# A change to a kernel

A Trainium2 kernel in raw Bass. Each change is traced through the code before it is run; then its result is given, and at the end why.

## The inputs

From the reference program:

~~~python
kernel_name = 'mk_sandwich_d1_jaxref_r8_0aab4e'
~~~

The reference program's inputs, by name, type and shape:

~~~text
L0_attn_input_states: float32 [4, 512, 512]
L0_attn_in_proj_w: float32 [18560, 512]
L0_attn_conv_w: float32 [10240, 1, 4]
L0_attn_conv_b: float32 [10240]
L0_attn_dt_bias: float32 [128]
L0_attn_A_log: float32 [128]
L0_attn_D: float32 [128]
L0_attn_norm_w: float32 [8192]
L0_attn_out_w: float32 [512, 8192]
L0_ffn_gate_w: float32 [8, 512]
L0_ffn_base_w: float32 [512, 512]
L0_ffn_base_b: float32 [512]
L0_ffn_lora_A: float32 [8, 16, 512]
L0_ffn_lora_B: float32 [8, 512, 16]
~~~

## The kernel

This version passes the check below. Parts that the changes do not touch are left out, as marked.

~~~python
from contextlib import ExitStack
import concourse.bass as bass
from concourse import mybir
F32 = mybir.dt.float32
F32R = mybir.dt.float32r
BF16 = mybir.dt.bfloat16
U32 = mybir.dt.uint32
ALU = mybir.AluOpType
ACT = mybir.ActivationFunctionType
P = 128
BATCH, SEQ, HID = 4, 512, 512
TOKENS = BATCH * SEQ
TILES = TOKENS // P
HEADS, HD, NS, GROUPS = 128, 64, 128, 8
HG = HEADS // GROUPS
HH = HG // 2
GW = HG * HD
HW = HH * HD
INTER = HEADS * HD
TAPS = 4
KT = HID // P
UT = 256
CU = UT // P
UNITS = TOKENS // UT
XC = GW // P
CT = XC + 2
GI = CU * 2
ITEMS = CT + GI
ORDER = [("tile", 0), ("tile", 1), ("tile", 2), ("tile", 3), ("tile", 4), ("gate", 0), ("tile", 5), ("tile", 6),
         ("gate", 1), ("tile", 7), ("tile", 8), ("tile", 9), ("gate", 2), ("gate", 3)]
AT_TILE = [ORDER.index(("tile", j)) for j in range(CT)]
AT_GATE = [ORDER.index(("gate", k)) for k in range(GI)]
NPRE = 4
# ... lines 34 to 40 stand in the diff
SCALING = 32.0 / 16.0
DT, WDL, EC, CUM, DD = range(NARR)
def phase_inputs(nc, a, dr):
    with ExitStack() as ctx:
        def sb(name, shape, dt=F32):
            return ctx.enter_context(nc.sbuf_tensor(name, shape, dt))
        def pb(name):
            return ctx.enter_context(nc.psum_tensor(name, [P, 512], F32))
        def sem(name):
            return ctx.enter_context(nc.semaphore(name))
# ... lines 51 to 85 left out
        x_in = [sem("i_x_in0"), sem("i_x_in1")]
        par_in = sem("i_par_in")
        xt_out = [sem("i_xt_out0"), sem("i_xt_out1")]
        zero_out = sem("i_zero_out")
        last_out = sem("i_last_out")
        consts = sem("i_consts")
        zeroed = sem("i_zeroed")
        stat = sem("i_stat")
        rstd_done = sem("i_rstd_done")
        var_eps = sem("i_var_eps")
        normed = sem("i_normed")
        turned = sem("i_turned")
        copied = sem("i_copied")
        hi_done = sem("i_hi_done")
        lo_done = sem("i_lo_done")
        dt_mm = sem("i_dt_mm")
        dt_raw = sem("i_dt_raw")
        v = sem("i_v")
        s = sem("i_s")
        cum_mm = sem("i_cum_mm")
        cum_t = sem("i_cum_t")
# ... lines 107 to 109 left out
        with nc.Block() as block:
            @block.sync
            def _(sp):
                sp.dma_start(wdt[:, :, :], a["wdt"]).then_inc(par_in, 16)
                for src, dst in ((a["dt_bias"], bias_b), (a["a_log"], alog_b), (a["d"], d_b)):
                    sp.dma_start(dst[:, :], src.partition_broadcast(P)).then_inc(par_in, 16)
                def load(t, i):
                    sp.dma_start(xin[:, i, :], x_v[bass.ds(t * P, P), :]).then_inc(x_in[i], 16)
                def store(n, i):
                    sp.wait_ge(lo_done, 2 * n + i + 1)
                    sp.dma_start(dr["xt"][bass.ds(n, 1), :, :, :, i * P:(i + 1) * P]
# ... lines 121 to 166 left out
            def _(dve):
# ... lines 168 to 170 left out
                with dve.Fori(0, TILES // 2) as n:
                    for i in range(2):
# ... lines 173 to 178 left out
                        dve.tensor_scalar(xn[:, i, :], xin[:, i, :], mv[:, i, 0:1], rstd[:, i, :],
                                          ALU.subtract, ALU.mult).then_inc(normed, 1)
# ... lines 181 to 192 left out
                dve.scalar_tensor_tensor(out=e[:, :], in0=z[:, :], scalar=-1.0, in1=z[:, :],
                                         op0=ALU.mult, op1=ALU.max).then_inc(v, 1)
# ... lines 195 to 221 left out
                for g in range(GROUPS):
                    part = slice(g * TILES, (g + 1) * TILES)
                    row = slice(g * HG, (g + 1) * HG)
                    dve.scalar_tensor_tensor(out=gt(dA)[:, part, :], in0=tok_of[:, part, DT, :], scalar=-1.0,
                                             in1=a_b[:, row].unsqueeze(1).broadcast_to([P, TILES, HG]),
                                             op0=ALU.mult, op1=ALU.mult)
# ... lines 228 to 237 left out
                dve.tensor_tensor(tok_of[:, :, WDL, :], gt(u), tok_of[:, :, DT, :], ALU.mult).then_inc(v, 1)
# ... lines 239 to 242 left out
            def _(act):
                with act.Fori(0, TILES // 2) as n:
                    for i in range(2):
                        act.wait_ge(turned, 2 * n + i + 1)
                        act.wait_ge(xt_out[i], 16 * n)
                        act.activation(xhl[:, i, 0, :, :].rearrange("p k t -> p (k t)"), pT[i][:, :],
                                       ACT.Copy).then_inc(hi_done, 1)
                act.wait_ge(v, 1)
                act.activation(e[:, :], e[:, :], ACT.Exp, scale=-1.0).then_inc(s, 1)
# ... lines 252 to 292 left out
def phase_mixer(nc, a, dr):
    with ExitStack() as ctx:
# ... lines 295 to 298 left out
        def sem(name):
            return ctx.enter_context(nc.semaphore(name))
        Wc = sb("Wc", [P, 2, CT, KT, P], F32R)
        Wg = sb("Wg", [P, 2, KT, GW], F32R)
        Wo = sb("Wo", [P, 2, XC, HID], F32R)
        raw = sb("raw", [P, 2, 512])
        params = sb("params", [P, GROUPS, PAR])
        par = sb("par", [P, PAR])
        xT = sb("xT", [P, 2, 2, KT, UT], F32R)
        hsT = sb("hsT", [P, 2, XC, UT])
        bcT = sb("bcT", [P, 2, 2, UT])
        pre = sb("pre", [P, NPRE, TAPS - 1 + UT])
        conv = sb("conv", [P, 2, UT])
        tails = sb("tails", [P, CT, TAPS - 1])
        zero3 = sb("zero3", [P, TAPS - 1])
# ... lines 314 to 317 left out
        S = sb("S", [P, STEPS, HH, P])
        state = sb("state", [P, GW])
        cdec = sb("cdec", [P, STEPS, HH])
        xtok = sb("xtok", [P, HW])
        xdt = sb("xdt", [P, HW])
        xw = sb("xw", [P, HW])
        xD = sb("xD", [P, HW])
        ya = sb("ya", [P, HW])
        yb = sb("yb", [P, HW])
        gg = sb("gg", [P, HW])
        sq = sb("sq", [P, HW], BF16)
        ss = sb("ss", [P, STEPS])
# ... lines 330 to 338 left out
        xt_in = [sem("xt_in0"), sem("xt_in1")]
        tok_in = [sem("tok_in0"), sem("tok_in1")]
        cum_in = [sem(f"cum_in{k}") for k in range(STEPS)]
        acc_in = [sem("acc_in0"), sem("acc_in1")]
        acc_out = [sem("acc_out0"), sem("acc_out1")]
        w_in = [sem("w_in0"), sem("w_in1")]
# ... lines 345 to 354 stand in the diff
            return 2 * ITEMS * q + ITEMS * s + i + 1
        def conv_n(q, s, j):
            return 2 * CT * q + CT * s + j + 1
        def pre_of(s, j):
            return (CT * s + j) % NPRE
        def chunk_n(q, s, c):
# ... lines 361 to 363 left out
        def earlier(unit, k=0):
            return k > 0 or unit[1] == 1 or not isinstance(unit[0], int) or unit[0] > 0
# ... lines 366 to 369 left out
        def inter_n(q, s, k):
            return 6 * q + STEPS * s + k - 1
        def state_n(q, s, k):
            return 6 * q + STEPS * s + k + 1
        def decay_n(q, s, k):
            return 4 * q + STEPS * s + k - 1
# ... lines 376 to 382 left out
        def slots(eng, body):
# ... lines 384 to 391 left out
                body((q, 1), (q + 1, 0), g, BATCH - 1, True)
            g = GROUPS - 1
            with eng.Fori(0, BATCH - 1) as v:
                q = v + g * BATCH
                body((q, 0), (q, 1), g, v, False)
                body((q, 1), (q + 1, 0), g, v, False)
# ... lines 398 to 418 stand in the diff
                                 ).then_inc(xt_in[s], 16)
                def load_tok(g, b, s):
                    sp.dma_start(tok[:, s, :, :, :].rearrange("p c a h -> p (c a h)"),
                                 dr["tok_f"][bass.ds(g * UNITS + 2 * b + s, 1)]
                                 .rearrange("o p n -> (o p) n")).then_inc(tok_in[s], 16)
                def load_cum(g, b, s, k):
                    row = g * TILES * HG + (b * 4 + 2 * s + k // 2) * HG + (k % 2) * HH
                    sp.dma_start(S[:, k, :, :].rearrange("p h i -> p (h i)"),
                                 dr["cum"][bass.ds(row, HH), :].rearrange("h i -> (h i)")
                                 .partition_broadcast(P)).then_inc(cum_in[k], 16)
                def load_acc(w, v, c):
# ... lines 430 to 432 left out
                    sp.dma_start(acc[:, c, :], dr["acc"][bass.ds(4 * v + 2 * s + c, 1)]
                                 .rearrange("o p n -> (o p) n")).then_inc(acc_in[c], 16)
                def store_acc(w, v, c):
                    q, s = w
                    sp.wait_ge(acc_ok, chunk_n(q, s, c))
                    sp.dma_start(dr["acc"][bass.ds(4 * v + 2 * s + c, 1)].rearrange("o p n -> (o p) n"),
                                 acc[:, c, :]).then_inc(acc_out[c], 16)
                def body(w, u, g, v, reload):
                    if w is None:
# ... lines 442 to 461 stand in the diff
                        load_xt(v + 1 if has_next else 0, s)
                    if u is not None:
                        if earlier(w):
                            sp.wait_ge(g_ok, step_n(q, s, -1))
                        load_tok(ug, ub, 1 - s)
                    for c in range(CU):
                        load_acc(w, v, c)
                    for k in range(STEPS):
# ... lines 470 to 484 stand in the diff
                    sp.wait_ge(acc_out[c], 16 * GROUPS * TILES // 2)
            @block.tensor
            def _(pe):
                def project(u, i, g, fresh):
                    q, s = u
                    if i == 0:
# ... lines 491 to 497 stand in the diff
                    n = 0
                    for k in range(KT):
                        for wl, xl in ((0, 0), (0, 1), (1, 0)):
                            if kind == "tile":
                                mm = pe.matmul(A[:, 0:UT], Wc[:, wl, j, k, :], xT[:, s, xl, k, :],
                                               start=(n == 0), stop=(n == 3 * KT - 1))
                            else:
                                half, c = j % 2, j // 2
                                mm = pe.matmul(A[:, :], xT[:, s, xl, k, c * P:(c + 1) * P],
                                               Wg[:, wl, k, half * HW:(half + 1) * HW],
                                               start=(n == 0), stop=(n == 3 * KT - 1))
                            n += 1
                    mm.then_inc(item, 1)
                def turn_x(w, k):
# ... lines 512 to 514 left out
                    if k == 1:
                        pe.wait_ge(silued, conv_n(q, s, CT - 1))
                    if earlier(w, k):
                        pe.wait_ge(x_copied, step_n(q, s, k - 1))
# ... lines 519 to 535 left out
                def scan(w, k):
                    q, s = w
                    pe.wait_ge(xdt_ok, step_n(q, s, k))
                    pe.wait_ge(s_ok, step_n(q, s, k))
                    if earlier(w, k):
                        pe.wait_ge(y_ok, step_n(q, s, k - 1))
# ... lines 542 to 545 left out
                    if has_inter(s, k):
                        pe.wait_ge(state_ok, state_n(q, s, k - 2))
                        half = (k % 2) * HW
                        pe.matmul(pI[:, :], bcT[:, s, 1, (k // 2) * P:(k // 2 + 1) * P],
                                  state[:, half:half + HW], start=True, stop=True).then_inc(inter, 1)
# ... lines 551 to 557 left out
                def turn_g(w, k):
                    q, s = w
                    pe.wait_ge(g_ok, step_n(q, s, k))
                    if earlier(w, k):
                        pe.wait_ge(g_lo, step_n(q, s, k - 1))
                    for j in range(4):
                        mm = pe.transpose(pG[:, j * P:(j + 1) * P], gg[:, j * P:(j + 1) * P], ident[:, :])
                    mm.then_inc(g_turned, 1)
# ... lines 566 to 572 stand in the diff
                    n = 0
                    for j in range(4):
                        for gl, wl in ((0, 0), (0, 1), (1, 0)):
                            mm = pe.matmul(pO[:, :], gT[:, gl, j, :], Wo[:, wl, (k % 2) * 4 + j, :],
                                           start=(k % 2 == 0 and n == 0), stop=(k % 2 == 1 and n == 11))
                            n += 1
                    mm.then_inc(o_mm, 1)
                def body(w, u, g, v, reload):
                    fresh = u is not None and u[1] == 0 and (w is None or reload)
                    ug = g if w is None else g + 1
                    def items(*which):
                        if u is not None:
                            for i in which:
                                project(u, i, ug, fresh)
                    if w is None:
                        items(*range(ITEMS))
# ... lines 589 to 610 left out
                    if u is not None:
                        score(u)
                        turn_x(u, 0)
                    items(12)
                    output(w, g, 3)
                    items(13)
                pe.wait_ge(consts, 4)
# ... lines 618 to 639 stand in the diff
                    act.wait_ge(item, item_n(q, s, i))
                    if kind == "gate":
                        half, c = j % 2, j // 2
                        if earlier(u):
                            act.wait_ge(g_ok, step_n(q, s, 2 * c + half) - STEPS)
                        act.activation(sgate[:, c, half * HW:(half + 1) * HW], pA[i % 2][:, :],
                                       ACT.Silu).then_inc(taken, 1)
                        return
                    n = 2 * CT * q + CT * s + j
                    if earlier(u, j // NPRE):
                        act.wait_ge(conved, n + 1 - NPRE)
                    act.activation(pre[:, pre_of(s, j), TAPS - 1:], pA[i % 2][:, 0:UT], ACT.Copy).then_inc(taken, 1)
                def silu(u, j):
# ... lines 653 to 655 left out
                    act.activation(out, conv[:, j % 2, :], ACT.Silu).then_inc(silued, 1)
                def copy_x(w, k):
                    q, s = w
                    act.wait_ge(turned, step_n(q, s, k))
                    if earlier(w, k):
                        act.wait_ge(xD_ok, step_n(q, s, k - 1))
                    act.activation(xtok[:, :], pX[:, :], ACT.Copy).then_inc(x_copied, 1)
                def relu(w, k):
# ... lines 664 to 667 left out
                    if has_inter(s, k) and has_state(s, k):
                        act.activation(cdec[:, k, :], S[:, k, :, P - 1], ACT.Copy).then_inc(cum_last, 1)
                        act.wait_ge(cum_last, decay_n(q, s, k))
                    for h in range(HH):
                        n = (k % 2) * HH + h
                        last = act.activation(S[:, k, h, :], S[:, k, h, :], ACT.Relu, scale=-1.0,
                                              bias=tok[:, s, k // 2, CUM, n:n + 1])
                    last.then_inc(relued, 1)
                def decay(w, k):
                    q, s = w
                    act.wait_ge(relued, step_n(q, s, k))
                    if has_inter(s, k) and has_state(s, k):
                        act.activation(cdec[:, k, :], cdec[:, k, :], ACT.Exp).then_inc(cdec_ok, 1)
                    act.activation(S[:, k, :, :], S[:, k, :, :], ACT.Exp, scale=-1.0).then_inc(exped, 1)
                def square(w, k):
                    q, s = w
                    act.wait_ge(g_ok, step_n(q, s, k))
                    act.activation(sq[:, :], gg[:, :], ACT.Square, scale=GW ** -0.5,
                                   accum_out=ss[:, k:k + 1]).then_inc(squared, 1)
                def hi(w, k):
                    q, s = w
                    act.wait_ge(g_turned, step_n(q, s, k))
                    if earlier(w, k):
                        act.wait_ge(o_mm, step_n(q, s, k - 1))
                    act.activation(gT[:, 0, :, :].rearrange("p j t -> p (j t)"), pG[:, :],
                                   ACT.Copy).then_inc(g_hi, 1)
                def body(w, u, g, v, reload):
                    def proj(*which):
                        if u is not None:
                            for i in which:
                                take(u, i)
                    def act_on(*which):
# ... lines 700 to 724 stand in the diff
                                act_on(*[j for kind, j in (ORDER[i],) if kind == "tile"])
                        for k in range(STEPS):
                            relu(u, k)
                        for k in range(STEPS):
# ... lines 729 to 770 stand in the diff
                    proj(11)
                    hi(w, 3)
                    square(w, 3)
# ... lines 774 to 807 stand in the diff
                    n = conv_n(q, s, j - 1)
                    tp = lambda x: par[:, j * (TAPS + 1) + x:j * (TAPS + 1) + x + 1]
                    dve.wait_ge(taken, item_n(q, s, AT_TILE[j]))
                    if earlier(u, j // 2):
                        dve.wait_ge(silued, conv_n(q, s, j - 2))
                    dve.tensor_copy(pre[:, r, 0:TAPS - 1],
                                    zero3[:, :] if s == 0 else tails[:, j, :]).then_inc(pre_ok, 1)
                    dve.tensor_scalar(conv[:, b, :], pre[:, r, TAPS - 1:], tp(TAPS - 1), tp(TAPS),
                                      ALU.mult, ALU.add).then_inc(tap, 1)
                    dve.wait_ge(pre_ok, n + 1)
                    for t in range(TAPS - 1):
                        dve.wait_ge(tap, (TAPS - 1) * n + t + 1)
                        ins = dve.scalar_tensor_tensor(out=conv[:, b, :], in0=pre[:, r, t:t + UT], scalar=tp(t),
                                                       in1=conv[:, b, :], op0=ALU.mult, op1=ALU.add)
                        if t < TAPS - 2:
                            ins.then_inc(tap, 1)
                        elif s == 0:
                            dve.tensor_copy(tails[:, j, :], pre[:, r, UT:UT + TAPS - 1]).then_inc(conved, 1)
                        else:
                            ins.then_inc(conved, 1)
                def mask_scores(w):
                    q, s = w
                    dve.wait_ge(bg, unit_n(q, s))
                    dve.tensor_tensor(Gm[:, :, :], pS[:, 0:CU * P].rearrange("p (c i) -> p c i", c=CU),
                                      mask[:, :].unsqueeze(1).broadcast_to([P, CU, P]), ALU.mult)
                    dve.tensor_copy(Bt[:, :, :].rearrange("p c n -> p (c n)"),
                                    pS[:, CU * P:2 * CU * P]).then_inc(bgc, 1)
                def scores(w, k):
# ... lines 836 to 838 left out
                    dve.wait_ge(exped, step_n(q, s, k))
                    dve.tensor_tensor(S[:, k, :, :], S[:, k, :, :],
                                      Gm[:, k // 2, :].unsqueeze(1).broadcast_to([P, HH, P]),
                                      ALU.mult).then_inc(s_ok, 1)
                def sums(w, k):
                    q, s = w
                    if earlier(w, k):
                        dve.wait_ge(g_ok, step_n(q, s, k - 1))
                    dve.wait_ge(xD_ok, step_n(q, s, k))
                    dve.wait_ge(intra, step_n(q, s, k))
                    ins = dve.tensor_tensor(ya[:, :], pY[:, :], xD[:, :], ALU.add)
                    if has_inter(s, k):
                        dve.wait_ge(inter, inter_n(q, s, k))
                        ins = dve.tensor_tensor(by_head(yb[:, :]), by_head(pI[:, :]),
                                                head_bc(tok_of(s, k, EC)), ALU.mult)
                    ins.then_inc(y_ok, 1)
                def update(w, k):
# ... lines 856 to 858 left out
                    half = slice((k % 2) * HW, (k % 2) * HW + HW)
                    dve.wait_ge(states, state_n(q, s, k))
                    if has_inter(s, k):
                        dve.wait_ge(decayed, decay_n(q, s, k))
                        dve.tensor_tensor(state[:, half], pS[:, :], state[:, half], ALU.add).then_inc(state_ok, 1)
                    else:
                        dve.tensor_copy(state[:, half], pS[:, :]).then_inc(state_ok, 1)
                def lo(w, k):
                    q, s = w
                    dve.wait_ge(g_hi, step_n(q, s, k))
                    dve.tensor_sub(gT[:, 1, :, :].rearrange("p j t -> p (j t)"), pG[:, :],
                                   gT[:, 0, :, :].rearrange("p j t -> p (j t)").bitcast(F32)).then_inc(g_lo, 1)
                def accumulate(w, c):
                    q, s = w
                    dve.wait_ge(o_mm, step_n(q, s, 2 * c + 1))
                    dve.wait_ge(r_ok, chunk_n(q, s, c))
                    dve.wait_ge(acc_in[c], 32 * q + 16 * s + 16)
                    dve.scalar_tensor_tensor(out=acc[:, c, :], in0=pO[:, :], scalar=rv[:, c:c + 1],
                                             in1=acc[:, c, :], op0=ALU.mult, op1=ALU.add).then_inc(acc_ok, 1)
                def body(w, u, g, v, reload):
                    def conv(*which):
# ... lines 880 to 897 stand in the diff
                        for k in range(STEPS):
                            scores(u, k)
                        return
                    if reload and w[1] == 1:
# ... lines 902 to 944 stand in the diff
                dve.wait_ge(par_in, 16)
                dve.tensor_copy(par[:, :], params[:, 0, :]).then_inc(par_ok, 1)
                dve.wait_ge(par_ok, 1)
                dve.wait_ge(consts, 4)
                slots(dve, body)
            @block.gpsimd
            def _(pool):
                def times(w, dst, k, arr):
                    return pool.tensor_tensor(by_head(dst[:, :]), by_head(xtok[:, :]),
                                              head_bc(tok_of(w[1], k, arr)), ALU.mult)
                def scale_x(w, k):
                    q, s = w
                    pool.wait_ge(x_copied, step_n(q, s, k))
                    if k == 0:
                        pool.wait_ge(tok_in[s], 16 * q + 16)
                    if earlier(w, k):
                        pool.wait_ge(intra, step_n(q, s, k - 1))
                    times(w, xdt, k, DT).then_inc(xdt_ok, 1)
                    if has_state(s, k):
                        if k > 0 or s == 1:
                            pool.wait_ge(states, state_n(q, s, k - 1))
                        elif earlier(w):
                            pool.wait_ge(states, 6 * q)
                        times(w, xw, k, WDL).then_inc(xw_ok, 1)
                    if earlier(w, k):
                        pool.wait_ge(y_ok, step_n(q, s, k - 1))
                    times(w, xD, k, DD).then_inc(xD_ok, 1)
                def gate(w, k):
                    q, s = w
                    pool.wait_ge(y_ok, step_n(q, s, k))
# ... lines 975 to 977 left out
                    if earlier(w, k):
                        pool.wait_ge(g_turned, step_n(q, s, k - 1))
                        pool.wait_ge(squared, step_n(q, s, k - 1))
                    pool.wait_ge(taken, item_n(q, s, AT_GATE[k]))
                    half = (k % 2) * HW
                    pool.tensor_tensor(gg[:, :], ya[:, :], sgate[:, k // 2, half:half + HW],
                                       ALU.mult).then_inc(g_ok, 1)
                def decay_state(w, k):
# ... lines 986 to 988 left out
                    half = slice((k % 2) * HW, (k % 2) * HW + HW)
                    pool.wait_ge(inter, inter_n(q, s, k))
                    pool.wait_ge(cdec_ok, decay_n(q, s, k))
                    pool.tensor_tensor(by_head(state[:, half]), by_head(state[:, half]),
                                       head_bc(cdec[:, k, :]), ALU.mult).then_inc(decayed, 1)
                def norm(w, c):
                    q, s = w
                    n = chunk_n(q, s, c - 1)
                    pool.wait_ge(squared, step_n(q, s, 2 * c + 1))
                    if earlier(w, c):
                        pool.wait_ge(acc_ok, n)
                    pool.tensor_tensor(rv[:, c:c + 1], ss[:, 2 * c:2 * c + 1], ss[:, 2 * c + 1:2 * c + 2],
                                       ALU.add).then_inc(ss_sum, 1)
                    pool.wait_ge(ss_sum, 2 * n + 1)
# ... lines 1003 to 1017 stand in the diff
                        scale_x(u, 0)
                    norm(w, 1)
                pool.memset(ident[:, :], 0.0).then_inc(consts, 1)
                pool.memset(mask[:, :], 1.0).then_inc(consts, 1)
                pool.wait_ge(consts, 3)
# ... lines 1023 to 1027 left out
def phase_experts(nc, a, dr, out):
    with ExitStack() as ctx:
# ... lines 1030 to 1033 left out
        def sem(name):
            return ctx.enter_context(nc.semaphore(name))
# ... lines 1036 to 1068 left out
        par_in = sem("f_par_in")
        pair_in = [sem("f_in0"), sem("f_in1")]
        pair_out = [sem("f_out0"), sem("f_out1")]
        (consts, v, var_ok, rsum, rstd_ok, xn_ok, turned, xT_ok, routed, gap_ok, ex_ok, low_ok, low_turned,
         lowT_ok, ffn, done) = (sem("f_" + n) for n in (
             "consts v var_ok rsum rstd_ok xn_ok turned xT_ok routed gap_ok ex_ok low_ok low_turned "
             "lowT_ok ffn done").split())
        by_expert = lambda t: t.rearrange("p (e r) -> p e r", e=E)
        with nc.Block() as block:
            @block.sync
            def _(sp):
# ... lines 1080 to 1083 left out
                def load(n, p):
                    for i in range(2):
                        t, j = 4 * n + 2 * p + i, 2 * p + i
                        sp.dma_start(y[:, j, :], dr["acc"][bass.ds(t, 1)]
                                     .rearrange("o p n -> (o p) n")).then_inc(pair_in[p], 16)
                        sp.dma_start(x[:, j, :], a["x"][bass.ds(t * P, P), :]).then_inc(pair_in[p], 16)
                def store(n, p):
                    for i in range(2):
                        t = 4 * n + 2 * p + i
                        sp.wait_ge(done, t + 1)
                        sp.dma_start(out[bass.ds(t * P, P), :], fo[:, i, :]).then_inc(pair_out[i], 16)
# ... lines 1095 to 1105 left out
            def _(pool):
# ... lines 1107 to 1113 left out
                with pool.Fori(0, TILES // NB) as n:
                    for c in range(2 * 3 * 2):
                        which, i = (c // 2) % 3, c % 2
                        pool.wait_ge(var_ok, 12 * n + c + 1)
                        pool.tensor_tensor(rs[:, i, which:which + 1], mv[:, i, which, 1:2], eps_t[:, :],
                                           ALU.add).then_inc(rsum, 1)
                        pool.wait_ge(rsum, 12 * n + c + 1)
                        pool.tensor_tensor(rs[:, i, which:which + 1], rs[:, i, which:which + 1], mhalf[:, :],
                                           ALU.pow).then_inc(rstd_ok, 1)
            @block.scalar
            def _(act):
                with act.Fori(0, TILES // NB) as n:
                    for p in range(2):
                        for i in range(2):
                            act.wait_ge(turned, 4 * n + 2 * p + i + 1)
                            act.activation(xnT[:, i, :, :].rearrange("p k t -> p (k t)"), pT[i][:, :],
                                           ACT.Copy).then_inc(xT_ok, 1)
# ... lines 1131 to 1133 left out
                        for i in range(2):
                            act.wait_ge(low_turned, 4 * n + 2 * p + i + 1)
                            act.activation(lowT[:, i, :], pL[i][0:ER, 0:P], ACT.Copy).then_inc(lowT_ok, 1)
# ... lines 1137 to 1165 left out
            def _(dve):
# ... lines 1167 to 1171 left out
                with dve.Fori(0, TILES // NB) as n:
# ... lines 1173 to 1177 left out
                    def variance(i, which, src):
                        step(dve.bn_stats(stats[:, i, :], src))
                        dve.memset(junk[:, :], 0.0)
                        dve.bn_aggr(mv[:, i, which, :], stats[:, i, :]).then_inc(var_ok, 1)
                    for p in range(2):
# ... lines 1183 to 1194 left out
                        for i in range(2):
                            j = 2 * p + i
                            dve.wait_ge(rstd_ok, r0 + 2 + i + 1)
                            dve.tensor_scalar(xn[:, i, :], x[:, j, :], mv[:, i, 1, 0:1], rs[:, i, 1:2],
                                              ALU.subtract, ALU.mult).then_inc(xn_ok, 1)
# ... lines 1200 to 1207 left out
                        for i in range(2):
# ... lines 1209 to 1216 left out
                            dve.tensor_tensor(by_expert(low[:, i, :]), by_expert(pR[i][:, E:NR]),
                                              wf[:, i, 2, :].unsqueeze(2).broadcast_to([P, E, RANK]),
                                              ALU.mult).then_inc(low_ok, 1)
# ... lines 1220 to 1244 left out
def kernel(**inputs):
# ... lines 1246 to 1252 left out
    gate, wx, wb, wc = (w[lo:hi].reshape(GROUPS, -1, HID) for lo, hi in (
# ... lines 1254 to 1287 left out
~~~

## The check

Each version is built for the chip and then run in the instruction-level simulator with its race detector on. The run must end, and the outputs must be finite and agree with the reference within bounds. A version can fail by a data race, a semaphore race, a deadlock, NaN or inf, wrong values, a read of memory that it has not written, or a refusal by the build. The simulator fills memory that was never written with NaN and refuses most reads of bytes that still belong to an earlier tile.

## Change 1, to the kernel above

~~~diff
--- before.py
+++ after.py
@@ -34,7 +34,9 @@
 STEPS = CU * 2
 PAR = CT * (TAPS + 1) + XC
 NARR = 5
-WPIECES = CT + 2 * KT + XC
+WG = 2 * KT
+PIECES = ([("c", j) for j in range(7)] + [("g", p) for p in range(WG)] + [("c", j) for j in range(7, CT)]
+          + [("o", j) for j in range(XC)])
 EPS = 1e-5
 E, TOPK, RANK = 8, 2, 16
 ER = E * RANK
@@ -345,10 +347,10 @@
         par_in = sem("par_in")
         (consts, item, taken, conved, silued, bg, bgc, turned, x_copied, xdt_ok, xw_ok, xD_ok, exped, s_ok,
          intra, inter, states, decayed, state_ok, y_ok, y_sum, g_ok, g_turned, g_hi, g_lo, o_mm, squared,
-         ss_sum, r_ok, acc_ok, w_hi, w_lo, pre_ok, tap, par_ok, cdec_ok, relued, cum_last) = (sem(n) for n in (
+         ss_sum, r_ok, acc_ok, wc_hi, wg_hi, wo_hi, wc_lo, wg_lo, wo_lo, pre_ok, tap, par_ok, cdec_ok, relued, cum_last) = (sem(n) for n in (
              "consts item taken conved silued bg bgc turned x_copied xdt_ok xw_ok xD_ok exped s_ok "
              "intra inter states decayed state_ok y_ok y_sum g_ok g_turned g_hi g_lo o_mm squared "
-             "ss_sum r_ok acc_ok w_hi w_lo pre_ok tap par_ok cdec_ok relued cum_last").split())
+             "ss_sum r_ok acc_ok wc_hi wg_hi wo_hi wc_lo wg_lo wo_lo pre_ok tap par_ok cdec_ok relued cum_last").split())
         def step_n(q, s, k):
             return 2 * STEPS * q + STEPS * s + k + 1
         def item_n(q, s, i):
@@ -398,21 +400,32 @@
             q = GROUPS * BATCH - 1
             body((q, 0), (q, 1), g, BATCH - 1, False)
             body((q, 1), None, g, BATCH - 1, False)
-        def w_n(g, p):
-            return WPIECES * g + p + 1
+        def raw_of(kind, j):
+            return raw[:, PIECES.index((kind, j)) % 2, :]
+        def raw_n(g, kind, j):
+            return 16 * (len(PIECES) // 2 * g + PIECES.index((kind, j)) // 2 + 1)
+        def wc_part(l, j):
+            return Wc[:, l, j, :, :].rearrange("p k c -> p (k c)")
+        def wg_part(l, p):
+            half, k = divmod(p, KT)
+            return Wg[:, l, k, half * HW:(half + 1) * HW]
+        def norm_of(j):
+            return par[:, CT * (TAPS + 1) + j:CT * (TAPS + 1) + j + 1]
         with nc.Block() as block:
             @block.sync
             def _(sp):
-                def weights(g, p, free):
-                    if free is not None:
-                        sp.wait_ge(w_lo, free)
-                    if p < CT:
-                        src = a["wc"][bass.ds(g * CT + p, 1), :, :].rearrange("o p n -> (o p) n")
-                    elif p < CT + 2 * KT:
-                        src = a["wg"][bass.ds(g * 2 * KT + p - CT, 1), :, :].rearrange("o p n -> (o p) n")
-                    else:
-                        src = a["wo"][bass.ds(g * XC + p - CT - 2 * KT, 1), :, :].rearrange("o p n -> (o p) n")
-                    sp.dma_start(raw[:, p % 2, :], src).then_inc(w_in[p % 2], 16)
+                split_of = {"c": (wc_lo, CT), "g": (wg_lo, WG), "o": (wo_lo, XC)}
+                source = {"c": a["wc"], "g": a["wg"], "o": a["wo"]}
+                def load_w(g, *which):
+                    for n in which:
+                        kind, j = PIECES[n]
+                        many = split_of[kind][1]
+                        if n >= 2 or not isinstance(g, int):
+                            old_kind, old = PIECES[n - 2]
+                            old_split, old_many = split_of[old_kind]
+                            sp.wait_ge(old_split, old_many * (g if n >= 2 else g - 1) + old + 1)
+                        sp.dma_start(raw[:, n % 2, :], source[kind][bass.ds(g * many + j, 1), :, :]
+                                     .rearrange("o p n -> (o p) n")).then_inc(w_in[n % 2], 16)
                 def load_xt(b, s):
                     sp.dma_start(xT[:, s, :, :, :].rearrange("p l k t -> p (l k t)").bitcast(F32),
                                  dr["xt"][bass.ds(2 * b + s, 1)].rearrange("o p l k t -> (o p) (l k t)")
@@ -442,20 +455,17 @@
                         sp.dma_start(params[:, :, :], a["params"]).then_inc(par_in, 16)
                         load_xt(0, 0)
                         load_tok(0, 0, 0)
-                        for p in range(WPIECES):
-                            weights(0, p, w_n(0, p - 2) if p >= 2 else None)
-                            if p == 2:
-                                load_xt(0, 1)
-                                for k in range(STEPS):
-                                    load_cum(0, 0, 0, k)
+                        load_w(0, 0, 1, 2)
+                        load_xt(0, 1)
+                        load_w(0, *range(3, len(PIECES)))
+                        for k in range(STEPS):
+                            load_cum(0, 0, 0, k)
                         return
                     q, s = w
                     has_next = not isinstance(v, int) or v < BATCH - 1
                     final = not has_next and not reload
-                    first = 0 if s == 0 else CT
-                    if reload:
-                        for p in range(first, first + 3):
-                            weights(g + 1, p, w_n(g + 1, p - 2))
+                    if reload and s == 0:
+                        load_w(g + 1, 0, 1)
                     ug, ub = (g, v) if s == 0 else (g, v + 1) if has_next else (g + 1, 0)
                     if u is not None and not final:
                         sp.wait_ge(item, item_n(u[0], u[1], -1))
@@ -470,15 +480,13 @@
                         if u is not None:
                             sp.wait_ge(intra, step_n(q, s, k))
                             load_cum(ug, ub, 1 - s, k)
-                        if reload:
-                            for p in [(3,), (4, 5), (6, 7, 8), (9,)][k]:
-                                if s == 0 or p < 2 * KT:
-                                    weights(g + 1, first + p, w_n(g + 1, first + p - 2))
                         if k == 3:
                             store_acc(w, v, 0)
+                        if reload:
+                            load_w(g + 1, *([(), (2, 3), (4, 5), (6, 7, 8)] if s == 0 else
+                                            [(9, 10, 11, 12), (13, 14), (15, 16), (17, 18, 19)])[k])
                     if reload and s == 1:
-                        for p in range(CT + 2 * KT, WPIECES):
-                            weights(g + 1, p, w_n(g + 1, p - 2))
+                        load_w(g + 1, *range(20, len(PIECES)))
                     store_acc(w, v, 1)
                 slots(sp, body)
                 for c in range(CU):
@@ -491,7 +499,10 @@
                         pe.wait_ge(xt_in[s], 16 * q + 16)
                     kind, j = ORDER[i]
                     if fresh:
-                        pe.wait_ge(w_lo, w_n(g, j if kind == "tile" else CT + KT * (1 + j % 2) - 1))
+                        if kind == "tile":
+                            pe.wait_ge(wc_lo, CT * g + j + 1)
+                        else:
+                            pe.wait_ge(wg_lo, WG * g + KT * (1 + j % 2))
                     if earlier(u, i // 2):
                         pe.wait_ge(taken, item_n(q, s, i - 2))
                     A = pA[i % 2]
@@ -566,7 +577,7 @@
                 def output(w, g, k):
                     q, s = w
                     if s == 0 and k < 2:
-                        pe.wait_ge(w_lo, w_n(g, CT + 2 * KT + 4 * k + 3))
+                        pe.wait_ge(wo_lo, XC * g + 4 * k + 4)
                     if k % 2 == 0 and earlier(w, k):
                         pe.wait_ge(acc_ok, chunk_n(q, s, k // 2 - 1))
                     pe.wait_ge(g_lo, step_n(q, s, k))
@@ -618,22 +629,24 @@
                 slots(pe, body)
             @block.scalar
             def _(act):
-                def split(g, p, used):
-                    act.wait_ge(w_in[p % 2], 16 * (WPIECES // 2 * g + p // 2 + 1))
+                def hi_c(g, j, used):
+                    n = PIECES.index(("c", j)) % 2
+                    act.wait_ge(w_in[n], raw_n(g, "c", j))
                     if used is not None:
-                        act.wait_ge(*used)
-                    if p < CT:
-                        act.activation(Wc[:, 0, p, :, :].rearrange("p k c -> p (k c)"), raw[:, p % 2, :],
-                                       ACT.Copy).then_inc(w_hi, 1)
-                    elif p < CT + 2 * KT:
-                        half, k = divmod(p - CT, KT)
-                        act.activation(Wg[:, 0, k, half * HW:(half + 1) * HW], raw[:, p % 2, :],
-                                       ACT.Copy).then_inc(w_hi, 1)
-                    else:
-                        j = p - CT - 2 * KT
+                        act.wait_ge(item, used)
+                    act.activation(wc_part(0, j), raw_of("c", j), ACT.Copy).then_inc(wc_hi, 1)
+                def hi_g(g, p, used):
+                    act.wait_ge(w_in[PIECES.index(("g", p)) % 2], raw_n(g, "g", p))
+                    if used is not None:
+                        act.wait_ge(item, used)
+                    act.activation(wg_part(0, p), raw_of("g", p), ACT.Copy).then_inc(wg_hi, 1)
+                def hi_o(g, j, used):
+                    if j == 0:
                         act.wait_ge(par_ok, g + 1)
-                        act.activation(Wo[:, 0, j, :], raw[:, p % 2, :], ACT.Copy,
-                                       scale=par[:, CT * (TAPS + 1) + j:CT * (TAPS + 1) + j + 1]).then_inc(w_hi, 1)
+                    act.wait_ge(w_in[PIECES.index(("o", j)) % 2], raw_n(g, "o", j))
+                    if used is not None:
+                        act.wait_ge(o_mm, used)
+                    act.activation(Wo[:, 0, j, :], raw_of("o", j), ACT.Copy, scale=norm_of(j)).then_inc(wo_hi, 1)
                 def take(u, i):
                     q, s = u
                     kind, j = ORDER[i]
@@ -700,25 +713,27 @@
                         if u is not None:
                             for j in which:
                                 silu(u, j)
-                    def new_weights(*which):
-                        for p in which:
-                            if reload and w[1] == 0:
-                                split(g + 1, p, (item, item_n(u[0], u[1], AT_TILE[p])))
-                            elif reload and p < 2 * KT:
-                                split(g + 1, CT + p, (item, item_n(w[0], w[1], ITEMS - 1)))
-                    def weights_out(half):
+                    def new_c(slot, *which):
+                        if reload and w[1] == slot:
+                            for j in which:
+                                hi_c(g + 1, j, item_n(w[0], 1, AT_TILE[j]))
+                    def new_g(*which):
                         if reload and w[1] == 1:
-                            for p in range(CT + 2 * KT + 4 * half, CT + 2 * KT + 4 * half + 4):
-                                split(g + 1, p, (o_mm, step_n(w[0], 1, 2 + half)))
+                            for p in which:
+                                hi_g(g + 1, p, item_n(w[0], 1, AT_GATE[2 + p // KT]))
+                    def new_o(*which):
+                        if reload and w[1] == 1:
+                            for j in which:
+                                hi_o(g + 1, j, step_n(w[0], 1, 2 + j // 4))
                     if w is None:
-                        for p in range(5):
-                            split(0, p, None)
-                            proj(p)
-                            if p >= 1:
-                                act_on(p - 1)
-                        for p in range(5, WPIECES):
-                            split(0, p, None)
+                        for j in range(5):
+                            hi_c(0, j, None)
+                            proj(j)
+                            if j >= 1:
+                                act_on(j - 1)
                         act_on(4)
+                        for kind, j in PIECES[5:]:
+                            {"c": hi_c, "g": hi_g, "o": hi_o}[kind](0, j, None)
                         for i in range(5, ITEMS):
                             proj(i)
                             if i < ITEMS - GI // 2:
@@ -729,42 +744,44 @@
                             decay(u, k)
                         copy_x(u, 0)
                         return
+                    new_g(0, 1)
                     copy_x(w, 1)
-                    new_weights(0)
                     proj(0, 1)
                     act_on(0)
-                    new_weights(1)
                     proj(2)
+                    new_g(2, 3)
                     act_on(1)
-                    new_weights(2)
                     proj(3)
                     act_on(2)
-                    new_weights(3)
                     copy_x(w, 2)
                     hi(w, 0)
                     square(w, 0)
                     act_on(3)
+                    new_c(0, 0, 1)
                     proj(4)
+                    new_g(4, 5)
                     if u is not None:
                         relu(u, 0)
                     proj(5)
                     act_on(4)
-                    new_weights(4)
                     copy_x(w, 3)
                     hi(w, 1)
                     square(w, 1)
-                    new_weights(5)
+                    new_g(6, 7)
                     proj(6, 7)
                     act_on(5)
+                    new_c(0, 2, 3)
                     if u is not None:
                         relu(u, 1)
-                    new_weights(6, 7)
+                    new_c(1, 7)
                     proj(8)
                     act_on(6)
                     hi(w, 2)
                     square(w, 2)
+                    new_c(1, 8, 9)
                     proj(9, 10)
                     act_on(7)
+                    new_c(0, 4)
                     if u is not None:
                         relu(u, 2)
                     act_on(8)
@@ -774,34 +791,27 @@
                     if u is not None:
                         relu(u, STEPS - 1)
                     act_on(9)
-                    new_weights(8, 9)
+                    new_c(0, 5, 6)
                     if u is not None:
                         copy_x(u, 0)
                         for k in range(STEPS):
                             decay(u, k)
                         take(u, 12)
-                    weights_out(0)
+                    new_o(0, 1, 2, 3)
                     if u is not None:
                         take(u, 13)
-                    weights_out(1)
+                    new_o(4, 5, 6, 7)
                 slots(act, body)
             @block.vector
             def _(dve):
-                def split(g, p):
-                    dve.wait_ge(w_hi, w_n(g, p))
-                    if p < CT:
-                        dst = Wc[:, :, p, :, :].rearrange("p l k c -> p l (k c)")
-                    elif p < CT + 2 * KT:
-                        half, k = divmod(p - CT, KT)
-                        dst = Wg[:, :, k, half * HW:(half + 1) * HW]
-                    else:
-                        j = p - CT - 2 * KT
-                        n = CT * (TAPS + 1) + j
-                        dve.scalar_tensor_tensor(out=Wo[:, 1, j, :], in0=raw[:, p % 2, :], scalar=par[:, n:n + 1],
-                                                 in1=Wo[:, 0, j, :].bitcast(F32), op0=ALU.mult,
-                                                 op1=ALU.subtract).then_inc(w_lo, 1)
-                        return
-                    dve.tensor_sub(dst[:, 1, :], raw[:, p % 2, :], dst[:, 0, :].bitcast(F32)).then_inc(w_lo, 1)
+                def lo_c(g, j):
+                    dve.wait_ge(wc_hi, CT * g + j + 1)
+                    dve.tensor_sub(wc_part(1, j), raw_of("c", j), wc_part(0, j).bitcast(F32)).then_inc(wc_lo, 1)
+                def lo_o(g, j):
+                    dve.wait_ge(wo_hi, XC * g + j + 1)
+                    dve.scalar_tensor_tensor(out=Wo[:, 1, j, :], in0=raw_of("o", j), scalar=norm_of(j),
+                                             in1=Wo[:, 0, j, :].bitcast(F32), op0=ALU.mult,
+                                             op1=ALU.subtract).then_inc(wo_lo, 1)
                 def convolve(u, j):
                     q, s = u
                     b, r = j % 2, pre_of(s, j)
@@ -880,18 +890,22 @@
                         if u is not None:
                             for j in which:
                                 convolve(u, j)
-                    def new_weights(*which):
-                        for p in which:
-                            if reload and w[1] == 0:
-                                split(g + 1, p)
-                            elif reload and p < 2 * KT:
-                                split(g + 1, CT + p)
+                    def new_c(slot, *which):
+                        if reload and w[1] == slot:
+                            for j in which:
+                                lo_c(g + 1, j)
+                    def new_o(*which):
+                        if reload and w[1] == 1:
+                            for j in which:
+                                lo_o(g + 1, j)
                     if w is None:
-                        for p in range(5):
-                            split(0, p)
-                            convolve(u, p)
-                        for p in range(5, WPIECES):
-                            split(0, p)
+                        for j in range(5):
+                            lo_c(0, j)
+                            convolve(u, j)
+                        for j in range(5, CT):
+                            lo_c(0, j)
+                        for j in range(XC):
+                            lo_o(0, j)
                         for j in range(5, CT):
                             convolve(u, j)
                         mask_scores(u)
@@ -902,43 +916,41 @@
                         dve.tensor_copy(par[:, :], params[:, bass.ds(g + 1, 1), :]
                                         .rearrange("p o n -> p (o n)")).then_inc(par_ok, 1)
                         dve.wait_ge(par_ok, g + 2)
-                    new_weights(0)
                     sums(w, 0)
                     conv(0)
                     update(w, 0)
-                    conv(1)
-                    new_weights(1, 2)
-                    conv(2)
-                    new_weights(3)
+                    conv(1, 2)
                     sums(w, 1)
                     lo(w, 0)
                     update(w, 1)
-                    conv(3, 4)
-                    new_weights(4)
+                    conv(3)
+                    new_c(0, 0, 1)
+                    conv(4)
                     sums(w, 2)
                     lo(w, 1)
                     update(w, 2)
-                    new_weights(5)
-                    conv(5, 6)
-                    new_weights(6, 7)
+                    conv(5)
+                    new_c(0, 2, 3)
+                    conv(6)
+                    new_c(1, 7)
                     accumulate(w, 0)
                     sums(w, 3)
                     lo(w, 2)
                     update(w, 3)
-                    conv(7, 8, 9)
+                    new_c(1, 8, 9)
+                    conv(7)
+                    new_c(0, 4)
+                    conv(8, 9)
                     lo(w, 3)
-                    new_weights(8, 9)
                     if u is not None:
                         mask_scores(u)
+                    new_c(0, 5, 6)
+                    if u is not None:
                         for k in range(STEPS):
                             scores(u, k)
-                    if reload and w[1] == 1:
-                        for p in range(CT + 2 * KT, CT + 2 * KT + 4):
-                            split(g + 1, p)
+                    new_o(0, 1, 2, 3)
                     accumulate(w, 1)
-                    if reload and w[1] == 1:
-                        for p in range(CT + 2 * KT + 4, WPIECES):
-                            split(g + 1, p)
+                    new_o(4, 5, 6, 7)
                 dve.memset(zero3[:, :], 0.0)
                 dve.memset(eps_t[:, :], EPS)
                 dve.memset(mhalf[:, :], -0.5).then_inc(consts, 1)
@@ -1003,15 +1015,32 @@
                     pool.tensor_tensor(rv[:, c:c + 1], rv[:, c:c + 1], eps_t[:, :], ALU.add).then_inc(ss_sum, 1)
                     pool.wait_ge(ss_sum, 2 * n + 2)
                     pool.tensor_tensor(rv[:, c:c + 1], rv[:, c:c + 1], mhalf[:, :], ALU.pow).then_inc(r_ok, 1)
+                def lo_g(g, p):
+                    pool.wait_ge(wg_hi, WG * g + p + 1)
+                    pool.tensor_tensor(wg_part(1, p), raw_of("g", p), wg_part(0, p).bitcast(F32),
+                                       ALU.subtract).then_inc(wg_lo, 1)
                 def body(w, u, g, v, reload):
                     if w is None:
+                        for p in range(WG):
+                            lo_g(0, p)
                         scale_x(u, 0)
                         return
+                    def new_g(*which):
+                        if reload and w[1] == 1:
+                            for p in which:
+                                lo_g(g + 1, p)
+                    new_g(0, 1)
                     for k in range(STEPS):
                         if k < STEPS - 1:
                             scale_x(w, k + 1)
+                        if k == 0:
+                            new_g(2, 3)
                         decay_state(w, k)
                         gate(w, k)
+                        if k == 0:
+                            new_g(4, 5)
+                        if k == 1:
+                            new_g(6, 7)
                         if k == 2:
                             norm(w, 0)
                     if u is not None:
~~~

### Trace

1. The diff, hunk by hunk.
 - Constants: `WPIECES` becomes `PIECES`, 26 entries: c0-c6 at 0-6, g0-g7 at 7-14, c7-c9 at 15-17, o0-o7 at 18-25.
 - Semaphores: `w_hi`, `w_lo` become `wc_hi/wg_hi/wo_hi` and `wc_lo/wg_lo/wo_lo`.
 - Sync: `load_w` into `raw[:, n % 2, :]`, counts in `w_in[n % 2]`; prologue and body schedules change.
 - Tensor: `project` and `output` wait on the per-kind lo semaphores.
 - Scalar: `hi_c`, `hi_g`, `hi_o`; new places in `body`, touching Wc, Wg, Wo plane 0.
 - Vector: `lo_c`, `lo_o`; no gate weights any more; new places in `body`.
 - Pool: `lo_g` writes Wg plane 1; placed among `scale_x`, `decay_state`, `gate`.

2. Raw slots. Piece n uses slot n % 2, 13 pieces per slot per group. `raw_n` gives 16*(13g + n//2 + 1): g=0, c0: 16; g=0, o7 (n=25): 16*13=208; g=1, c0: 224. Each load waits for the lo of piece n-2, and the lo follows the hi, which waited on `w_in`. For n=0 with a loop g, `PIECES[-2]` is o6 and the wait is 8*(g_new-1)+7. No slot is overwritten early, and a slot's semaphore has one DMA in flight. The Trainium skill's DMA page asks for exactly that, one semaphore per in-flight slot.

3. Piece coverage in a reload. Sync, s=0: 0,1 then 2,3 / 4,5 / 6,7,8. Sync, s=1: 9-12 / 13,14 / 15,16 / 17-19 / 20-25. Total 26. Scalar, s=0: c0..c6; s=1: g0..g7, c7, c8, c9, o0..o7. The orders agree, so `CT*g+j+1`, `WG*g+p+1` and `XC*g+j+1` count correctly.

4. Is an old weight overwritten while still in use? `new_c` waits for `item_n(w[0], 1, AT_TILE[j])`, the last old use of tile j. `new_g` waits for `AT_GATE[2 + p // KT]`, items 12 and 13, the last users of each half. `new_o` waits for `o_mm` at step 2 or 3, the last users of each half of Wo. All lo writes follow the hi count. These accesses are ordered. `hi_o` waits `par_ok` only for j == 0, but later ones are behind it on the same queue and the semaphore does not fall.

5. Prologue. Scalar does c0-c4 with `proj`, then `PIECES[5:]` in order. Vector does `lo_c(0, 0..4)` with convolve, the remaining c, then o. Pool does all g. g0 at n=7 needs c5's lo, which Vector reaches after `convolve(u, 4)`; that needs `taken` of tile 4, already given by `proj(4)`, and silu(2). c7 at n=15 needs g6's lo from Pool. No engine waits for a later one. The prologue leaves `wg_hi` = 8, `wg_lo` = 8. The `cum` loads move to the end, but `relu` follows all the weights.

6. Legality of Pool's subtract: all operands are SBUF, 512 columns, output F32R, same partitions. Pool touches no PSUM here, as the Trainium skill's PSUM page requires. Whether the build accepts an F32R output from Pool is not settled by any printed line; the Trainium skill does not say.

7. Reload slot with s=0, w=(3,0), u=(3,1), g=0. Pieces 2,3 need lo of c0,c1, on Vector after `conv(3)`; Scalar gives their hi after `act_on(3)`, which needs only that conv. Pieces 4,5 need c2,c3, on Vector after `conv(5)`, with hi after `act_on(5)`. c4's lo follows `conv(7)`, its hi follows `act_on(7)`. c5,c6 follow `mask_scores(u)` on Vector; Scalar reaches them after `act_on(9)`. Pool has no weights here. This slot closes on the printed lines, save for Tensor's omitted order.

8. Reload slot with s=1, w=(3,1), u=(4,0), g=0. Pool order now: `new_g(0,1)`, `scale_x(w,1)`, `new_g(2,3)`, `decay_state(w,0)`, `gate(w,0)`, `new_g(4,5)`, `scale_x(w,2)`, `decay_state(w,1)`, and so on. Scalar order: `new_g(0,1)`, copy_x 1, proj 0,1, `act_on(0)`, `proj(2)`, `new_g(2,3)`, `act_on(1)`, proj 3, `act_on(2)`, copy_x 2, hi 0, square 0, `act_on(3)`, `proj(4)`, `new_g(4,5)`.

9. Can g2,g3 stall? Vector's `update(w,0)` waits for `decayed`, and Pool's `decay_state(w,0)` now stands behind `lo_g` of g2,g3. Their hi follows `act_on(0)` and `proj(2)`. Vector runs `conv(0)` before `update(w,0)`, so `act_on(0)` is met. No loop among Scalar, Vector and Pool; Tensor's place for item 2 is omitted.

10. The same question for g4,g5. Pool cannot leave `new_g(4,5)` until `wg_hi` reaches 8*1+4+1 = 13; g0-g3 bring it only to 12. The increment to 13 is Scalar's `hi_g(1, 4, ...)`, placed after `act_on(3)`. `act_on(3)` is `silu(u,3)`, reading `conv[:, 1, :]`, the result of Vector's `convolve(u,3)`. The wait in silu is among the omitted lines, but without it silu would read a buffer not yet convolved, and `conved` has that purpose.

11. Vector before that convolution: `sums(w, 1)`, `lo(w, 0)`, `update(w, 1)`, `conv(3)`. In `update`, `if has_inter(s, k): dve.wait_ge(decayed, decay_n(q, s, k))`. Does (s=1, k=1) have both state and inter? `state_n` steps 6 per q, with s=0 giving 1-4 and s=1, k=0,1 giving 5,6. `decay_n` steps 4 per q: (0,2),(0,3),(1,0),(1,1). So (1,1) counts in both; here `decayed` must reach 4*3+4*1+1-1 = 16.

12. The sixteenth `decayed` comes only from Pool's `decay_state(w,1)`, behind `new_g(4,5)`. The loop: Pool waits for g4's hi; Scalar waits in `act_on(3)` for conv 3; Vector waits in `update(w,1)` for `decayed` 16; Pool holds it. Queue order on each engine fixes all three positions, so no timing escapes it. An ordinary slot has no `new_g`, so the first three batches run.

13. Remaining places. c8,c9 on Vector stand behind `sums(w,3)`, and Tensor item 10 needs c8; whether `scan(w,3)` precedes item 10 is in omitted lines. o0-o7 close by the `o_mm` waits.

14. Weighing: buffers, counts and overwrites are ordered. The three-engine wait of step 12 is certain on every schedule and is met in the first reload, slot w=(3,1). The F32R output on Pool is only an open point that would come earlier, at build. The forecast is that the kernel stops with Pool, Scalar and Vector waiting on each other.

Verdict before the run: it deadlocks (chance of passing: 4 in 100).

### Result

The version deadlocked.

~~~text
DeadlockException: Deadlock detected!
simulate(): machine quiescent with 8 timeline(s) still parked — deadlock:
  Core 0: ACT waits for DVE, DVE waits for PL, PL waits for ACT.
  The program has branches, so an instruction said to be still to come may never run.
  Core 0: ACT is stuck at I-5569 (Activation, kernel.py:669): conved (Sem141) is 83 and must be >= 84. DVE I-6706 (TensorScalarPtr, kernel.py:830) adds 1 on each pass of its loop, and DVE is stuck in that loop at I-7829; 69 more instructions would add to it.
  Core 0: DVE is stuck at I-7829 (TensorTensor, kernel.py:873): decayed (Sem155) is 15 and must be >= 16. PL I-9096 (TensorTensor, kernel.py:1004) adds 1 on each pass of its loop, and PL is stuck in that loop at I-9462; 15 more instructions would add to it.
  Core 0: PL is stuck at I-9462 (TensorTensor, kernel.py:1020): wg_hi (Sem169) is 12 and must be >= 13. ACT I-5493 (Activation, kernel.py:642) adds 1 on each pass of its loop, and ACT is stuck in that loop at I-5569; 7 more instructions would add to it.
  Core 0: SP is stuck at I-10819 (FusedRegOps, just before kernel.py:427): wg_lo (Sem172) is 12 and must be >= 13. PL I-9421 (TensorTensor, kernel.py:1020) adds 1 on each pass of its loop, and PL is stuck in that loop at I-9462; 7 more instructions would add to it.
  Core 0: PE is stuck at I-2960 (EventSemaphore, just before kernel.py:554): xdt_ok (Sem147) is 30 and must be >= 31. PL I-9043 (TensorTensor, kernel.py:965) a
~~~

## Trying a fix

Step 12 found this loop: ACT wants `conved` 84 (conv 3), DVE wants `decayed` 16, PL holds it while wanting `wg_hi` 13. Pool must take g4, g5 after `decay_state(w, 1)`; g6, g7 move likewise, clear of `scale_x(w, 3)`.

~~~diff
--- before.py
+++ after.py
@@ -1038,7 +1038,7 @@
                         decay_state(w, k)
                         gate(w, k)
-                        if k == 0:
+                        if k == 1:
                             new_g(4, 5)
-                        if k == 1:
+                        if k == 2:
                             new_g(6, 7)
                         if k == 2:
~~~

`decay_state(w, 1)` and `gate(w, 1)` wait only for work ahead of Scalar's g4, so the loop opens; `scale_x(w, 3)` and `gate(w, 2)` likewise need nothing behind g6. The piece order and counts stay. The remaining risk is c8 and c9: Tensor's left-out order must put `scan(w, 3)` ahead of item 10, which is likely but unproven. A pass is expected. Chance of passing: 82 in 100.

The patched version passed the check.

The run confirms that the loop is gone and that no other fault shows in the simulator; the patched version was not run on a chip. The patch cures the fault. The risk named in the try was not the only one in left-out lines: Tensor's item 8 waits for the `wg_lo` of g7, which now follows `gate(w, 2)`, so Tensor must also put `scan(w, 2)` and `turn_g(w, 1)` ahead of item 8; the passing run bears this out. It gives up earlier places for g4 to g7, so pieces 13 to 16 load behind later Pool work. Whether putting g4, g5 between `decay_state(w, 1)` and `gate(w, 1)` would do rests on Tensor's left-out order. Moving g6, g7 was not tested alone.

## Why change 1 failed

The rule comes from the code: each engine meets its waits in its own program order, so a cycle of waits through three queues has no exit.

Before the change Vector did the gate-weight subtraction, so Pool waited on no weight and its state decay never stood behind one.

A chip would hang too: the Trainium skill's page on debugging hangs names an unsatisfiable set of semaphore waits as a cause.

The trace in hindsight. Steps 10 to 12 decided it, and they hold. The result settles step 6's doubt: the build accepted Pool's subtract with its F32R output, since the program reached the simulator. The wait in `silu`, inferred in step 10 from left-out lines, is confirmed by the message, and so is step 11's inference that the inter case applies. Step 13's doubt about c8 and Tensor item 10 rested on left-out lines; the patched version keeps those placements and finished, so it is no deadlock in the simulator.

To carry over. When work with a semaphore wait moves to another engine's queue, list what that queue still owes the others behind the new wait, and follow the awaited increment back through each engine's order, in the rare reload slot as well as the ordinary one.
